# A change to a kernel

A Trainium2 kernel in Tile. Each change is traced through the code before it is run; then its result is given, and at the end why.

## The inputs

From the reference program:

~~~python
kernel_name = 'mk_metaformer_d2_conv_nchw256_62c28a'
~~~

The reference program's inputs, by name, type and shape:

~~~text
x: float32 [8, 256, 32, 32]
L0_conv_ln_w: float32 [256]
L0_conv_ln_b: float32 [256]
L0_conv_W_in: float32 [256, 1024]
L0_conv_conv_w: float32 [512, 4]
L0_conv_conv_b: float32 [512]
L0_conv_W_x: float32 [512, 48]
L0_conv_W_dt: float32 [16, 512]
L0_conv_b_dt: float32 [512]
L0_conv_A_log: float32 [512, 16]
L0_conv_Dp: float32 [512]
L0_conv_W_out: float32 [512, 256]
L0_ffn_gate_w: float32 [256, 8]
L0_ffn_gate_b: float32 [8]
L0_ffn_W1: float32 [8, 256, 512]
L0_ffn_b1: float32 [8, 512]
L0_ffn_W2: float32 [8, 512, 256]
L0_ffn_b2: float32 [8, 256]
L1_conv_w_hw: float32 [32, 1, 3, 3]
L1_conv_b_hw: float32 [32]
L1_conv_w_w: float32 [32, 1, 1, 11]
L1_conv_b_w: float32 [32]
L1_conv_w_h: float32 [32, 1, 11, 1]
L1_conv_b_h: float32 [32]
L1_conv_ln_g: float32 [32]
L1_conv_ln_b: float32 [32]
L1_conv_in_proj_w: float32 [128, 32]
L1_conv_conv1d_w: float32 [64, 1, 4]
L1_conv_conv1d_b: float32 [64]
L1_conv_x_proj_w: float32 [34, 64]
L1_conv_dt_proj_w: float32 [64, 2]
L1_conv_dt_proj_b: float32 [64]
L1_conv_A_log: float32 [64, 16]
L1_conv_D: float32 [64]
L1_conv_out_proj_w: float32 [32, 64]
L1_ffn_attention_mask: float32 [8, 1, 1, 4096]
L1_ffn_wr: float32 [256, 1]
L1_ffn_br: float32 [1]
L1_ffn_w1: float32 [256, 1024]
L1_ffn_b1: float32 [1024]
L1_ffn_w2: float32 [1024, 256]
L1_ffn_b2: float32 [256]
~~~

## The kernel

This version passes the check below. Parts that the changes do not touch are left out, as marked.

~~~python
import heapq
from contextlib import ExitStack
import concourse.bass as bass
import concourse.tile as tile
from concourse import mybir
from concourse._compat import with_exitstack
from concourse.masks import make_identity
F32 = mybir.dt.float32
BF16 = mybir.dt.bfloat16
AF = mybir.ActivationFunctionType
ALU = mybir.AluOpType
AX = mybir.AxisListType
PSUM = bass.MemoryType.PSUM
DRAM = bass.MemoryType.DRAM
P = 128
B, C, L = 8, 256, 1024
N = 512
# ... lines 18 to 20 left out
E, HE = 8, 512
# ... lines 22 to 25 left out
NB = 16
NI = NB // 2
SB = 256
# ... lines 29 to 32 left out
UNIT_AT = [16, 48, 80, 112, 144, 176, 208, 240, 272, 304, 336, 368, 400, 432, 480, 512]
PLAN = [
    dict(put=7.03, experts=(180, 8.0), combine=(398, 2.34), taps=(471, 4.1), mamba=464, assemble=(496, 1.41), ranks=503, ffn=(532, 3.84), finish=(661, 2.76)),
    dict(put=4.68, experts=(357, 7.81), combine=(505, 1.12), taps=(550, 1.2), mamba=551, assemble=(563, 2.31), ranks=626, ffn=(745, 3.84), finish=(768, 4.5)),
    dict(put=5.28, experts=(465, 5), combine=(562, 2.94), taps=(619, 4.15), mamba=643, assemble=(689, 1.88), ranks=695, ffn=(808, 1.69), finish=(862, 4.62)),
# ... lines 38 to 43 stand in the diff
TAPS_B = [(0, 0)] + [(d, 0) for d in range(-5, 6) if d]
class Ctx:
    def __init__(self, tc):
        self.tc, self.nc, self.n = tc, tc.nc, 0
    def t(self, pool, shape, tag, dt=F32, bufs=None):
        self.n += 1
        return pool.tile(list(shape), dt, tag=tag, name=f"{tag}_{self.n}", bufs=bufs)
PE, ACT, DVE, POOL, SP = "PE", "ACT", "DVE", "POOL", "SP"
ENGINES = (PE, ACT, DVE, POOL, SP)
HOP = 0.08
# ... lines 54 to 58 left out
class Buf:
    def __init__(self, pool, line=None):
        self.pool, self.v, self.slot, self.left, self.last = pool, None, None, 0, 0.0
        self.line = line
        self.writers, self.readers, self.first = [], [], (float("inf"), 0)
        pool.bufs.append(self)
    def preset(self, tile):
        self.first, self.v, self.slot = (-1, 0), tile, 0
        self.pool.free.remove((0.0, 0))
        self.pool.taken += 1
        self.pool.handed += 1
        self.pool.out += 1
class Line:
    def __init__(self):
        self.bufs = []
    def begin(self):
# ... lines 75 to 81 stand in the diff
    def has(self, n, buf):
# ... lines 83 to 95 stand in the diff
        heir, make = self.heir
        new = 100 + len(heir.got)
        heir.got[new] = lambda: make(slot)
        heir.most, heir.late = heir.most + 1, (heir.late[0], heir.late[1] + 1)
        heir.free.append((at, new))
    def start(self):
        self.bufs.sort(key=lambda b: b.first)
# ... lines 103 to 110 stand in the diff
        self.out += 1
        if buf.line is not None:
            self.queue.remove(buf)
class Step:
    def __init__(self, engine, us, prio, run, table, lat, bufs, fresh):
        self.engine, self.us, self.prio, self.run, self.table, self.lat = engine, us, prio, run, table, lat
        self.bufs, self.fresh = bufs, fresh
        self.needs, self.then, self.waits, self.end = set(), [], 0, 0.0
        self.scan, self.opens = False, None
class Flow:
    def __init__(self, table):
        self.steps, self.table, self.warm = [], table, None
    def step(self, engine, us, prio, run, reads=(), writes=(), fills=(), claims=(), table=None, lat=0.0, scan=False):
        bufs = list(dict.fromkeys([*reads, *writes, *fills, *claims]))
        fresh = list(dict.fromkeys([*writes, *fills, *claims]))
        s = Step(engine, us * (PACE if engine == PE else 1.0), prio, run, table, lat, bufs, fresh)
        for b in fresh:
            b.first = min(b.first, (prio, len(self.steps)))
        s.scan = scan
        for b in reads:
            assert b.writers or b.slot is not None, "read before it is written"
            s.needs.update(b.writers)
        for b in writes:
            s.needs.update(b.writers, b.readers)
        for b in reads:
            b.readers.append(s)
        for b in (*writes, *fills):
            b.writers.append(s)
        for b in bufs:
            b.left += 1
        self.steps.append(s)
        return s
    def dma(self, prio, kb, run, reads=(), writes=(), fills=(), claims=(), us=0.4):
        return self.step(SP, us, prio, run, reads, writes, fills, claims, lat=3.4 + kb / 250)
    def run(self):
# ... lines 146 to 153 left out
        for pool in {b.pool for s in self.steps for b in s.bufs}:
# ... lines 155 to 158 left out
        scans = [(s.prio, s.n, s) for s in self.steps if s.scan]
        heapq.heapify(scans)
        left = len(self.steps)
        def earliest(s):
            at = now[s.engine]
            for d in s.needs:
                at = max(at, d.end + ((DRAIN if d.engine == PE else 0.0) + HOP if d.engine != s.engine or d.lat else 0.0))
            taken = {}
            for b in s.fresh:
                if b.v is None:
# ... lines 169 to 175 stand in the diff
        def choose(e, limit):
            heap, seen, able = ready[e], [], []
            while heap and len(seen) < 40 and heap[0][0] <= limit:
                seen.append(heapq.heappop(heap))
                s = seen[-1][2]
                at = earliest(s)
                if at is not None:
                    switch = s.table is not None and s.table != tables[0]
# ... lines 184 to 187 left out
            for i in able:
                if i is able[0] and i[3] <= now[e] + 0.05 or i[3] + i[4] <= able[0][3] + 0.3:
                    return i[2:]
            return able[0][2:] if able else None
        while left:
# ... lines 193 to 199 left out
            ready[s.engine].remove((s.prio, s.n, s))
            heapq.heapify(ready[s.engine])
            for b in s.fresh:
                if b.v is None:
                    b.pool.take(b)
            if s.opens is not None:
                s.opens.begin()
            if s.engine == PE and self.warm is not None and at - now[PE] > 0.7:
                self.warm(int(min((at - now[PE]) / 0.3, 8)), now[PE])
            if s.engine == ACT and s.table is not None and s.table != tables[0]:
                self.table(s.table)
                tables[0] = s.table
# ... lines 212 to 219 left out
            for b in s.bufs:
                b.left -= 1
                b.last = max(b.last, s.end)
                if not b.left:
                    b.pool.back(b.last, b.slot)
# ... lines 225 to 229 left out
def layers(g, ctx, x, a, out):
    tc, nc = g.tc, g.nc
    w = ctx.enter_context(tc.tile_pool(name="w0", bufs=1))
    p = ctx.enter_context(tc.tile_pool(name="p0", bufs=1))
    def load(shape, src, tag):
        t = g.t(w, shape, tag)
        nc.sync.dma_start(t, src)
        return t
    late_loads = []
    def load_late(shape, src, tag):
# ... lines 240 to 247 stand in the diff
    nc.vector.tensor_scalar_mul(centre[:, 1], g.mean256, -1.0)
    nc.vector.tensor_tensor(centre[:, 0], g.ident, centre[:, 1], ALU.add)
    ch = load([P, NC0, 23], a["ch0"], "ch0")
    lnw = load([P, KC, 2], a["ln0"], "ln0")
# ... lines 252 to 260 left out
    fb2 = w_dt[32:33, :C]
    late_loads.append(lambda: nc.sync.dma_start(fb2, a["fb2"]))
    w_out = g.t(w, [P, NC0, 2 * P + E], "w_out")
    w_out_src = a["W_out"].rearrange("(k p) n -> p k n", p=P)
    late_loads.append(lambda: nc.sync.dma_start(w_out[:, :, :P], w_out_src[:, :, :P]))
# ... lines 266 to 272 stand in the diff
    res = g.t(w, [P, KC, P + E], "res")
    nc.vector.tensor_copy(res[:, 0, :P], g.ident)
    nc.vector.tensor_copy(res[:, 1, E:], g.ident)
    gsum = g.t(w, [P, 1, E], "gsum")
    earlier = g.t(w, [P, P], "earlier")
# ... lines 278 to 289 left out
    nc.vector.tensor_tensor_scan(count, ones[:, :NX], ones[:, :NX], -1.0, ALU.mult, ALU.add)
    turn_of = g.t(w, [P, 1, E], "turn_of")
    nc.vector.tensor_scalar(turn_of[:, 0], count[:, :E], -1.0, float(E), ALU.mult, ALU.add)
# ... lines 293 to 309 left out
    neg_a1 = g.t(w, [P, DS], "neg_a1")
# ... lines 311 to 327 left out
    tables = {"exp": "natural_log_exp_and_others"}
    def table(name):
        if name in tables:
            nc.scalar.preload_act_table_set(tables[name])
    flow = Flow(table)
    step, dma = flow.step, flow.dma
    def tiles(tag, shape, n, dt=F32, where=None, in_order=True, **kw):
        return Pool(lambda i: g.t(p if where is None else where, shape, f"{tag}{i}", dt, 1), n, in_order, **kw)
    def x_whole(i):
        return g.t(p, [P, KC * HE + FC], f"x{i}", bufs=1)
# ... lines 338 to 348 stand in the diff
        "xn": tiles("xn", [P, KC, N + 2], 1),
        "tail": tiles("tail", [P, NC0, 3], 1),
        "pre": tiles("pre", [P, 3 + N], 2),
        "xs0": tiles("xs0_", wide2, 1), "xs1": tiles("xs1_", wide2, 1),
        "sz0": tiles("sz0_", wide2, 1), "sz1": tiles("sz1_", wide2, 1),
# ... lines 354 to 356 left out
        "rows": tiles("rows", [4 * DS, N], 4, where=g.dram),
        "bc": tiles("bc", wide2, 4),
        "dbu": tiles("dbu", wide2, 6, free=shared, late=(PLAN[0]["taps"][0] - 8, 4)),
        "state": tiles("state", [P, NC0, DS], 2),
        "raw": tiles("raw", [P, N // P, E], 2),
        "mv": tiles("mv", [P, N // P, 2], 2),
        "bn": tiles("bn", [P, 2, 6], 2, in_order=False),
        "xo": tiles("xo", [P, 2, C], 3, in_order=False),
        "gx": tiles("gx", [P, NB, C], 4, where=g.dram),
# ... lines 366 to 372 left out
        "xg": tiles("xg", [P, 2, C], 2, in_order=False),
        "slots_y": tiles("slots_y", [NX * SB, C], 2, where=g.dram),
        "xb": tiles("xb", [P, 2, C], 2, in_order=False),
        "we": tiles("we", [P, KC * HE + FC], 3, in_order=False),
        "xbt": tiles("xbt", [P, KC, SB], 1, in_order=False),
        "hid": tiles("hid", [P, FC, SB], 2, in_order=False),
        "ys": tiles("ys", [P, 2, C], 2, in_order=False),
        "wdiag": tiles("wdiag", [P, 2, P], 2, in_order=False),
        "xc": tiles("xc", [P, 2, C], 3, in_order=False),
    }
    pool["x"].left_to(pool["we"], x_whole)
    for name, heir in (("xs1", "dbu"), ("dt1", "bc"), ("sz1", "bc")):
        pool[name].left_to(pool[heir], pool[name].make)
    pool["dtx1"].left_to(pool["xg"], lambda i: pool["dtx1"].make(i)[:, :, :C])
    readers = {"x": [[] for _ in slots_x], "t": [[] for _ in slots_t]}
    pool["token"] = Pool(lambda i: i, 8, in_order=False)
    pool["slots_x"] = Pool(lambda i: i, len(slots_x))
    pool["slots_t"] = Pool(lambda i: i, len(slots_t))
    def buf(name, line=None):
        b = Buf(pool[name], line)
        if line is not None:
            line.bufs.append(b)
        return b
    last_put = [False]
    def gpsimd(us, prio, run, reads=(), writes=(), fills=(), lat=0.0, scan=False):
        def go():
            last_put[0] = False
            run()
        return step(POOL, us, prio, go, reads, writes, fills, lat=lat, scan=scan)
    def banks(n=1):
        return [buf("mm") for _ in range(n)]
    still = g.t(w, [P, P], "still", BF16)
    nc.gpsimd.memset(still, 0.0)
    wide = still.unsqueeze(1).to_broadcast([P, N // P, P])
    live = [None]
    def warm(n, now):
        if live[0] is not None:
            for _ in range(n):
                nc.tensor.matmul(live[0].v[:, 0], still, wide, start=False, stop=False)
        elif pool["y"].free and pool["y"].free[0][0] < now:
            t = pool["y"].make(0)
# ... lines 414 to 418 left out
    def other_weights(prio):
# ... lines 420 to 424 left out
        dma(prio, 1500, loads, writes=[loaded], us=9.0)
# ... lines 426 to 444 left out
        def rest():
# ... lines 446 to 449 left out
            nc.vector.tensor_copy(bias1, t.v[:, 40:42])
            nc.vector.tensor_reduce(wsum1, ch1[:, COL_CONV : COL_CONV + 4], AX.X, ALU.add)
            nc.vector.scalar_tensor_tensor(
                bias1[:, 0:1], bias1[:, 0:1], wsum1, ch1[:, COL_CB : COL_CB + 1], ALU.mult, ALU.add
            )
# ... lines 455 to 461 stand in the diff
            neg_a1, ch1[:, COL_A : COL_A + DS], AF.Exp), [loaded], [weights], table="exp")
        step(DVE, 3.0, prio + 2, rest, [loaded, t, w_xm, taps1], [weights])
    def clear_slots(prio):
        zero = buf("xg")
        cols = SB * C // P
        gpsimd(0.4, prio, lambda: nc.gpsimd.memset(zero.v, 0.0), writes=[zero])
        for i in range(len(slots_x)):
            for at in range(0, NX, 4):
                m = min(4, NX - at)
                def clear(i=i, at=at, m=m):
                    to = slots_x[i].rearrange("(p r) c -> p (r c)", p=P)[:, at * cols : (at + m) * cols]
                    readers["x"][i].append(nc.sync.dma_start(
                        to.rearrange("p (m r) -> p m r", m=m),
                        zero.v.rearrange("p h c -> p (h c)").unsqueeze(1).to_broadcast([P, m, cols])).ins)
# ... lines 476 to 478 left out
        b, hf = u["b"], u["hf"]
# ... lines 480 to 485 left out
    def norm(i, prio):
        u = units[i]
        hf = u["hf"]
# ... lines 489 to 498 left out
        def rstd():
            r = sq.v[:, :N]
            nc.scalar.activation(r, var.v, AF.Ln, bias=g.eps_vim, scale=1.0 + 1e-5)
            nc.scalar.activation(r, r, AF.Exp, scale=-0.5)
        def scaled(k):
            nc.vector.scalar_tensor_tensor(xn.v[:, k, :N], xc[k].v, lnw[:, k, 0:1], sq.v[:, :N], ALU.mult, ALU.mult)
# ... lines 505 to 508 left out
        step(ACT, 1.3, prio + 1.5, rstd, [var], [sq], table="exp")
        for k in range(KC):
            step(DVE, 0.74, prio + 2, lambda k=k: scaled(k), [xc[k], sq], fills=[xn])
        def shifted():
            for k in range(KC):
                nc.gpsimd.tensor_scalar(xn.v[:, k, :N], xn.v[:, k, :N], lnw[:, k, 1:2], None, ALU.add)
        gpsimd(1.2, prio + 2.2, shifted, [], [xn])
    def project(i, cp, z, prio):
        u = units[i]
        hf = u["hf"]
        name = ("sz" if z else "xs") + str(cp)
        dst = u[name] = buf(name)
        xn = u["xn"]
        if not z and hf == 0 and cp == 0:
            u["tail"] = buf("tail")
        if z:
            for n in range(2):
                (t,) = banks()
                def gates(t=t, n=n):
                    for h in range(2):
                        at = (2 * n + h) * P
                        for k in range(KC):
                            nc.tensor.matmul(
                                t.v[:, h * C : (h + 1) * C], xn.v[:, k, at : at + P], w_z[:, k, cp * C : (cp + 1) * C],
# ... lines 533 to 540 left out
                step(ACT, 0.65, prio + 2, silu, [t], fills=[dst], table="silu")
            return
        for n in range(2):
            c = 2 * cp + n
# ... lines 545 to 551 left out
            step(ACT, 0.6, prio + n + 0.2, lambda t=t, pre=pre: nc.scalar.copy(pre.v[:, 3:], t.v), [t], fills=[pre])
# ... lines 553 to 566 left out
            step(ACT, 0.7, prio + 2, lambda n=n, tc_=tc_, c=c: nc.scalar.activation(
                dst.v[:, n], tc_.v, AF.Silu, bias=ch[:, c, COL_CB : COL_CB + 1]), [tc_], fills=[dst], table="silu")
    def rows_of(i, prio):
# ... lines 570 to 573 left out
        def product(cp):
            for c in (2 * cp, 2 * cp + 1):
                nc.tensor.matmul(t.v[: 4 * DS], w_x[:, c], u[f"xs{cp}"].v[:, c % 2], start=c == 0, stop=c == NC0 - 1)
        for cp in range(2):
            step(PE, 1.8, prio, lambda cp=cp: product(cp), [u[f"xs{cp}"]], [t], claims=[dbl])
# ... lines 579 to 585 stand in the diff
            step(PE, 0.9, prio, lambda n=n, left=left, right=right: nc.tensor.matmul(
                v[n].v, left, right(), start=True, stop=True), [made], [v[n]], claims=[*v, l, dts])
            step(ACT, 0.6, prio + 0.5, lambda n=n: nc.scalar.activation(l.v[:, n * N : (n + 1) * N], v[n].v, AF.Abs), [v[n]], fills=[l])
            if not soon:
                step(ACT, 0.6, prio + 0.6, lambda n=n: nc.scalar.activation(dts.v[:, n], v[n].v, AF.Relu), [v[n]], fills=[dts])
        step(ACT, 1.1, prio + 1, lambda: nc.scalar.activation(l.v, l.v, AF.Exp, scale=-1.0), [], [l], table="exp")
        step(ACT, 1.15, prio + 1, lambda: nc.scalar.activation(l.v, l.v, AF.Ln, bias=g.one), [], [l], table="exp")
        if soon:
            for n in range(2):
                step(DVE, 0.72, prio + 1.5, lambda n=n: nc.vector.scalar_tensor_tensor(
                    dts.v[:, n], v[n].v, 0.0, l.v[:, n * N : (n + 1) * N], ALU.max, ALU.add), [v[n], l], fills=[dts])
        else:
# ... lines 598 to 603 stand in the diff
        dbl = u["dbl"]
# ... lines 605 to 611 stand in the diff
        for k in range(N // P):
            nc.tensor.matmul(
                y.v[:, n, k * P : (k + 1) * P], src[:, k * P : (k + 1) * P], g.ident,
                start=start and k == 0, stop=stop and k == N // P - 1, is_transpose=True,
            )
    def scan_pair(prio, dts, dtxs, n, bt, ct, y, scales, initial, last, stop, paired, turned=False):
# ... lines 618 to 635 stand in the diff
        def sums():
            if stop and n == 0:
                live[0] = None
            for j in range(1 if paired else 2):
                if turned:
                    turned_onto(y, n, dbu.v[:, j], False, stop and (paired or j == 1))
                    continue
                nc.tensor.matmul(
                    y.v[:, n], g.ident, dbu.v[:, j], start=False, stop=stop and (paired or j == 1)
                )
        step(PE, (0.45 if turned else 0.9) * (1 if paired else 2), prio + 2.5, sums, [dbu], [y], scan=True)
    def start_y(y, skips, xs, prio):
        def go(n):
            nc.tensor.matmul(y.v[:, n], skips[n], xs.v[:, n], start=True, stop=False)
            if n == 0:
                live[0] = y
        for n in range(2):
            step(PE, 0.9, prio, lambda n=n: go(n), [xs], fills=[y])
    def start_turned(y, xs, cp, prio):
        own = buf("dbu")
        def scaled():
            for n in range(2):
                c = 2 * cp + n
                nc.gpsimd.tensor_scalar(own.v[:, n], xs.v[:, n], ch[:, c, COL_D : COL_D + 1], None, ALU.mult)
# ... lines 660 to 663 left out
        gpsimd(1.2, prio, scaled, [xs], [own])
        for n in range(2):
            step(PE, 0.45, prio, lambda n=n: go(n), [own], fills=[y])
    def turn_back(sz, prio):
# ... lines 668 to 673 left out
        for n in range(2):
            step(ACT, 0.6, prio + 0.2, lambda n=n: nc.scalar.copy(sz.v[:, n], t[n].v), [t[n]], [sz])
    def end_y(y, sz, prio):
        for n in range(2):
            step(DVE, 0.72, prio, lambda n=n: nc.vector.tensor_tensor(
                sz.v[:, n], sz.v[:, n], y.v[:, n], ALU.mult), [y], [sz])
    def scan_unit(i, pos):
        u = units[i]
        if u["hf"] == 0:
            u["state"] = buf("state")
        else:
            u["state"] = units[i - 1]["state"]
        state = u["state"]
        for cp in range(2):
            y = buf("y")
            start_turned(y, u[f"xs{cp}"], cp, pos + DS * cp)
            for sp in range(DS // 2):
                at = pos + DS * cp + 2 * sp
                both = buf("bc"), buf("bc")
                for j in range(2):
                    row = j * DS + 2 * sp
                    dma(at - 6, 512, lambda j=j, row=row, both=both: nc.sync.dma_start(
                        both[j].v, u["rows"].v[row : row + 2].partition_broadcast(P)), [u["rows"]], [both[j]])
                for n in range(2):
                    c = 2 * cp + n
                    scan_pair(
# ... lines 700 to 706 stand in the diff
            turn_back(u[f"sz{cp}"], pos + DS * (cp + 1) + 0.5)
    def small_rstd(mv, rstd, shift, eps, prio, made, fill):
        step(ACT, 0.5, prio, lambda: (
            nc.scalar.activation(rstd(), mv()[:, :, 1:2], AF.Ln, bias=eps),
            nc.scalar.activation(rstd(), rstd(), AF.Exp, scale=-0.5)), made, fills=fill[:1], table="exp")
        def product():
            nc.gpsimd.tensor_tensor(shift(), mv()[:, :, 0:1], rstd(), ALU.mult)
            nc.gpsimd.tensor_scalar(shift(), shift(), -1.0, None, ALU.mult)
        gpsimd(0.3, prio, product, [*made, fill[0]], fills=fill[1:])
    def tokens(i, prio):
# ... lines 717 to 725 left out
        for j in range(nb):
# ... lines 727 to 747 left out
            step(DVE, 0.17, now + 0.5, lambda po=po, j=j: nc.vector.tensor_copy(
# ... lines 749 to 754 left out
        gpsimd(0.2, now - 1, lambda: nc.gpsimd.tensor_scalar(mv.v[:, :, 0:1], mv.v[:, :, 0:1], -1.0 / C, None, ALU.mult), [], [mv])
# ... lines 756 to 761 left out
        step(ACT, 0.5, now, lambda: (
            nc.scalar.activation(rstd.v[:, blks], mv.v[:, :, 1:2], AF.Ln, bias=g.eps5, scale=1.0 / C),
            nc.scalar.activation(rstd.v[:, blks], rstd.v[:, blks], AF.Exp, scale=-0.5)), [mv], fills=[rstd], table="exp")
        gpsimd(0.2, now, lambda: nc.gpsimd.tensor_tensor(
            shift.v[:, blks], mv.v[:, :, 0:1], rstd.v[:, blks], ALU.mult), [mv, rstd], fills=[shift])
        def gate():
            lg = grp["logits"].v[:, blks]
            wide = [P, nb, E]
            nc.gpsimd.tensor_tensor(raw.v, raw.v, grp["rstd"].v[:, blks].to_broadcast(wide), ALU.mult)
            nc.gpsimd.tensor_tensor(lg, gsum.to_broadcast(wide), grp["shift"].v[:, blks].to_broadcast(wide), ALU.mult)
            nc.gpsimd.tensor_tensor(lg, lg, raw.v, ALU.add)
            nc.gpsimd.tensor_tensor(lg, lg, gate_b.unsqueeze(1).to_broadcast(wide), ALU.add)
        gpsimd(0.8, now, gate, [grp["rstd"], grp["shift"]], [raw], [grp["logits"]])
    def route(n, prio):
# ... lines 776 to 789 left out
        def softmax2():
            tot = small([P, NB, 1], 0)
            nc.vector.tensor_reduce(tot, lg.v, AX.X, ALU.add)
            nc.vector.reciprocal(tot, tot)
            nc.vector.tensor_tensor(lg.v, lg.v, tot.to_broadcast(wide), ALU.mult)
        def sels():
            return [small(wide, 384 + 128 * i) for i in range(3)]
        def choose(i):
            left, one, same = small(wide, 128), small([P, NB, 1], 0), small(wide, 256)
            sel, sel1, sel2 = sels()
            if i:
                nc.vector.scalar_tensor_tensor(left, sel1, -2.0, lg.v, ALU.mult, ALU.add)
# ... lines 802 to 804 left out
            nc.vector.tensor_tensor(same, same, turn_of.to_broadcast(wide), ALU.mult)
            nc.vector.tensor_reduce(one, same, AX.X, ALU.max)
            nc.vector.tensor_tensor(to, same, one.to_broadcast(wide), ALU.is_equal)
            if i:
                nc.vector.tensor_tensor(sel, sel1, sel2, ALU.add)
# ... lines 810 to 814 left out
        def sums():
# ... lines 816 to 818 left out
            nc.vector.tensor_tensor_scan(
                upto.rearrange("p e j -> p (e j)"), carry.rearrange("p e j -> p (e j)"),
                per_block.rearrange("p e j -> p (e j)"), 0.0, ALU.mult, ALU.add,
# ... lines 822 to 825 left out
            slot = small(wide, 768)
            nc.vector.tensor_tensor(
                slot, upto.rearrange("p e j -> p j e"), pt.v[:, :P].rearrange("p (j e) -> p j e", e=E), ALU.add
            )
        expert = grp["expert"] = buf("expert")
        def ends():
            most = NB * P // SB
            parts = small([P, E, most], 0)
            nc.vector.tensor_scalar(parts, count[:, :most].unsqueeze(1).to_broadcast([P, E, most]), float(SB), None, ALU.mult)
            nc.vector.tensor_tensor(parts, small([P, E, 1], 896).to_broadcast([P, E, most]), parts, ALU.is_gt)
            blocks = small([P, E], 904)
            nc.vector.tensor_reduce(blocks.unsqueeze(2), parts, AX.X, ALU.add)
            end = small([P, E], 912)
            nc.vector.tensor_tensor_scan(end, ones[:, :E], blocks, 0.0, ALU.mult, ALU.add)
        def ends2():
            end, blocks = small([P, E], 912), small([P, E], 904)
            of = small([P, NX, E], 0)
            nc.vector.tensor_tensor(
                of, end.unsqueeze(1).to_broadcast([P, NX, E]), count[:, :NX].unsqueeze(2).to_broadcast([P, NX, E]), ALU.is_le
            )
            ef = small([P, NX], 256)
            nc.vector.tensor_reduce(ef.unsqueeze(2), of, AX.X, ALU.add)
# ... lines 848 to 850 left out
            slot = small(wide, 768)
# ... lines 852 to 898 left out
        step(POOL, 1.4, prio, run, sources, fills=[slots], lat=3.0)
# ... lines 900 to 907 left out
        dma(prio, 256, run, [slots], [xb]).opens = line
# ... lines 909 to 930 left out
        at = []
# ... lines 932 to 940 left out
    def turn(xb, line, prio):
# ... lines 942 to 948 left out
        step(PE, 0.7, prio, go, [xb], [t], claims=[xbt])
# ... lines 950 to 969 left out
    def second(hid, we, prio, extra=None):
# ... lines 971 to 1001 left out
    def acc_tile(i):
        return pool["dbu"].tile(i).rearrange("p a n -> p (a n)").rearrange("p (h w) -> p h w", h=32)
# ... lines 1004 to 1019 left out
    def combine(n, prio, each):
# ... lines 1021 to 1024 left out
        for m in range(NI):
            j, i = m // 2 * 2, m % 2
            two = slice(j, j + 2)
# ... lines 1028 to 1032 left out
            late = n >= 2
            for h in range(2):
                blk = i * NI + j + h
                ys, ds = buf("ys", line), None if late else buf("wdiag", line)
                for q in range(2):
                    idx, wt = grp[f"slot{q}"], grp[f"weight{q}"]
# ... lines 1039 to 1042 left out
                    if not late:
                        step(ACT, 0.4, now - 1, lambda q=q, ds=ds, wt=wt, blk=blk: nc.scalar.activation(
                            ds.v[:, q], g.ident, AF.Copy, scale=wt.v[:, blk]), [wt], fills=[ds])
                def product(h=h, blk=blk, ys=ys, ds=ds, xc=xc, t=t):
                    rows = slice(32 * (blk // 4), 32 * (blk // 4) + 32)
                    at = t.v[:, h * C : (h + 1) * C]
                    if ds is not None:
# ... lines 1050 to 1052 left out
                    nc.tensor.matmul(at, grp["cwt"].v[rows], b2[rows, blk % 4], start=ds is None, stop=True)
                def weighted(h=h, blk=blk, ys=ys, xo=xo, t=t):
                    nc.vector.scalar_tensor_tensor(
                        xo.v[:, h], ys.v[:, 0], grp["weight0"].v[:, blk], t.v[:, h * C : (h + 1) * C], ALU.mult, ALU.add
                    )
                    nc.vector.scalar_tensor_tensor(
                        xo.v[:, h], ys.v[:, 1], grp["weight1"].v[:, blk], xo.v[:, h], ALU.mult, ALU.add
                    )
                if late:
                    step(PE, 0.5, now, product, [grp["cwt"], xc], fills=[t], claims=[xo])
                    step(DVE, 1.2, now + 0.2, weighted, [ys, t, grp["weight0"], grp["weight1"]], fills=[xo])
# ... lines 1064 to 1066 left out
            if late:
                step(DVE, 0.9, now + 0.3, lambda xo=xo, xc=xc: nc.vector.tensor_tensor(
                    xo.v, xo.v, xc.v, ALU.add), [xc], [xo])
            else:
                step(ACT, 0.6, now + 0.3, lambda xo=xo, t=t: nc.scalar.copy(
                    xo.v, t.v.rearrange("p (h c) -> p h c", h=2)), [t], [xo])
            dma(now + 0.5, 256, lambda xo=xo, two=two, i=i: nc.sync.dma_start(x1.v[:, two, i], xo.v), [xo], fills=[x1])
# ... lines 1074 to 1078 left out
            step(DVE, 1.1, now + 0.5, stats, [xo], [bn], [mv])
            small_rstd(lambda two=two, i=i: mv.v[:, two, i], lambda two=two, i=i: rs.v[:, two, i, 0:1],
                       lambda two=two, i=i: rs.v[:, two, i, 1:2], g.eps6, now + 0.7, [mv], [rs, rs])
            if i == 0:
                xz = buf("xz")
            for h in range(2):
                step(ACT, 0.4, now + 0.8, lambda h=h, i=i, xz=xz, xo=xo, j=j: nc.scalar.activation(
                    xz.v[:, h].rearrange("p (q i c) -> p i q c", q=4, i=2)[:, i],
                    xo.v[:, h, P:].rearrange("p (q c) -> p q c", q=4),
                    AF.Identity, bias=rs.v[:, j + h, i, 1:2], scale=rs.v[:, j + h, i, 0:1]), [xo, rs], fills=[xz])
            if i:
# ... lines 1090 to 1096 left out
                def evict(k, tz=tz, h0=4 * j):
                    src = tz.v[:, k * 2 * P : (k + 1) * 2 * P].rearrange("p (h w) -> p h w", w=32)
                    dst = pad_a[:, 1 + h0 : 9 + h0, 5:37] if k == 0 else pad_b[:, 5 + h0 : 13 + h0]
                    nc.scalar.copy(dst, src)
                for k in range(2):
                    step(ACT, 0.4, now + 1, lambda k=k, f=evict: f(k), [tz], fills=[(at_a, at_b)[k]])
    def taps_of(n, prio, each):
        grp = groups[n]
        acc_a, acc_b = grp["acc_a"], grp["acc_b"] = buf("acc_a"), buf("acc_b")
        for k, (acc, at, taps, scale, m) in enumerate(
            [(acc_a, grp["pad_a"], TAPS_A, taps_a, P), (acc_b, grp["pad_b"], TAPS_B, taps_b, DI1)]
        ):
            for i, (dy, dx) in enumerate(taps):
                def go(i=i, dy=dy, dx=dx, acc=acc, scale=scale, m=m, k=k, taps=taps):
# ... lines 1111 to 1114 left out
                    if i == 0:
                        nc.scalar.activation(acc.v[:m], src, AF.Identity, bias=scale[:, len(taps) :], scale=scale[:, 0:1])
                    else:
                        nc.vector.scalar_tensor_tensor(acc.v[:m], src, scale[:, i : i + 1], acc.v[:m], ALU.mult, ALU.add)
                now = prio + each * (i + k * len(TAPS_A))
                step(DVE if i else ACT, 1.7, now, go, [at], [acc])
    def mamba_in(n, prio, prio_z):
# ... lines 1122 to 1126 left out
        step(DVE, 1.25, prio, lambda: nc.vector.transpose(
            mt.v[:m], pad_b[DI1:, 5:37].rearrange("p h w -> p (h w)")), [grp["pad_b"]], [mt])
        xc, var = banks(2), banks(2)
        for hf in range(2):
# ... lines 1131 to 1138 left out
            def rstd(hf=hf, cols=cols):
                r = sq.v[:m, cols]
                nc.scalar.activation(r, var[hf].v[:m], AF.Ln, bias=g.eps5[:m])
                nc.scalar.activation(r, r, AF.Exp, scale=-0.5)
            step(ACT, 1.3, prio + 2, rstd, [var[hf]], [sq], table="exp")
            def scaled(hf=hf, cols=cols):
                def by_token(t):
                    return t.rearrange("p (h c) -> p h c", c=32)
                nc.vector.scalar_tensor_tensor(
                    tokens_in(slice(3, 3 + L)).rearrange("p (c h) -> p h c", h=32)[:, 16 * hf : 16 * hf + 16],
                    by_token(xc[hf].v[:m]), lnw1[:, 0:1], by_token(sq.v[:m, cols]), ALU.mult, ALU.mult,
                )
            step(DVE, 1.0, prio + 2.5, scaled, [xc[hf], sq], fills=[xn])
        gpsimd(0.2, prio + 2, lambda: nc.gpsimd.tensor_copy(tokens_in(slice(3)), edge1), fills=[xn])
        xs, sz = grp["xs"], grp["sz"] = buf("xs0"), buf("sz0")
        dts, dtxs = grp["dt"], grp["dtx"] = buf("dt0"), buf("dtx0")
        rows, parts = [], []
        for hf in range(2):
# ... lines 1157 to 1162 left out
            step(PE, 3.6, prio + 3, conv, [xn], [t], claims=[xs])
            step(ACT, 0.7, prio + 4, lambda hf=hf, t=t: nc.scalar.activation(
                xs.v[:, hf], t.v, AF.Silu, bias=bias1[:, 0:1]), [t], fills=[xs], table="silu")
        for hf in range(2):
# ... lines 1167 to 1169 left out
            step(ACT, 0.7, prio_z + 1, lambda hf=hf, t=t: nc.scalar.activation(
                sz.v[:, hf], t.v, AF.Silu, bias=bias1[:, 1:2]), [t], fills=[sz], table="silu")
        for hf in range(2):
            (t,) = banks()
            dbl, rw = buf("dbl"), buf("rows")
            m6 = 6 * DS
            step(PE, 0.9, prio + 4.5, lambda hf=hf, t=t: nc.tensor.matmul(
                t.v[:m6], w_x1, xs.v[:, hf], start=True, stop=True), [xs], [t], claims=[dbl])
            step(ACT, 0.6, prio + 5, lambda t=t, dbl=dbl: nc.scalar.activation(
                dbl.v[:m6], t.v[:m6], AF.Identity, bias=g.ident[:m6, 4:5]), [t], [dbl])
# ... lines 1180 to 1186 stand in the diff
        state, y = buf("state1"), buf("y")
        start_y(y, [skip1, skip1], grp["xs"], pos)
        for sp in range(DS // 2):
            for hf in range(2):
                both = buf("bc"), buf("bc")
                for j in range(2):
                    def fetch(j=j, hf=hf, sp=sp, both=both):
                        at = j * DS + 2 * sp
                        rows = grp["rows"][hf].v.rearrange("(i m) n -> i m n", i=2)[:, at : at + 2]
                        nc.sync.dma_start(both[j].v.rearrange("p s n -> p (s n)"), rows.rearrange(
                            "i s n -> i (s n)").unsqueeze(0).to_broadcast([DI1, 2, 2 * N]))
                    dma(pos + 2 * sp + hf - 6, 512, fetch, [grp["rows"][hf]], [both[j]])
                scan_pair(
# ... lines 1200 to 1206 stand in the diff
    def mamba_out(n, prio):
        grp = groups[n]
        om, m = buf("sq"), 2 * GC
        for hf in range(2):
            (t,) = banks()
            step(PE, 0.9, prio, lambda hf=hf, t=t: nc.tensor.matmul(
                t.v[:m], w_out1, grp["sz"].v[:, hf], start=True, stop=True), [grp["sz"]], [t], claims=[om])
            step(ACT, 0.6, prio + 0.5, lambda hf=hf, t=t: nc.scalar.copy(
# ... lines 1215 to 1217 left out
        step(DVE, 1.25, prio + 1, lambda: nc.vector.transpose(
            acc.v[DI1:].rearrange("p h w -> p (h w)"), om.v[:m]), [om], fills=[acc])
    def assemble(n, prio, each):
# ... lines 1221 to 1223 left out
        step(DVE, 0.2, prio - 1, lambda: nc.vector.tensor_scalar(
            rs.v[:, :, :, 2:3], rs.v[:, :, :, 0:1], 1.0, None, ALU.add), [], [rs])
        for j in range(NI):
# ... lines 1227 to 1233 left out
            def added(xc=xc, t=t):
                at = xc.v[:, :, P:].rearrange("p i (q c) -> p q i c", q=4)
                nc.vector.tensor_tensor(at, t.v[:, : 2 * P].rearrange("p (q i c) -> p q i c", q=4, i=2), at, ALU.add)
            step(DVE, 0.45, now + 0.5, added, [t, xc], fills=[xc])
            for i in range(2):
                step(ACT, 0.4, now, lambda i=i, j=j, xc=xc: nc.scalar.activation(
                    xc.v[:, i, :P], xc.v[:, i, :P], AF.Identity, bias=rs.v[:, j, i, 1:2], scale=rs.v[:, j, i, 2:3]),
# ... lines 1241 to 1243 left out
            def stats(xc=xc, bn=bn, junk=junk, j=j):
# ... lines 1245 to 1249 left out
                for i in range(2):
                    at = i * NI + j
                    nc.vector.scalar_tensor_tensor(
                        junk.v[:, :C], xc.v[:, i], 1.0, wr, ALU.mult, ALU.mult, accum_out=tok.v[:, 2, at]
                    )
            step(DVE, 1.0, now + 0.7, stats, [xc], [bn, junk], [tok])
    def ranks(n, prio):
# ... lines 1257 to 1259 left out
        step(ACT, 0.5, prio, lambda: (
            nc.scalar.activation(col[3](), col[1](), AF.Ln, bias=g.eps5),
            nc.scalar.activation(col[3](), col[3](), AF.Exp, scale=-0.5)), [], [tok], table="exp")
        def weights():
            nc.vector.scalar_tensor_tensor(col[4](), col[0](), -1.0, col[3](), ALU.mult, ALU.mult)
            nc.vector.tensor_tensor(col[5](), col[2](), col[3](), ALU.mult)
            nc.vector.scalar_tensor_tensor(col[5](), col[4](), wr_sum, col[5](), ALU.mult, ALU.add)
            nc.vector.tensor_scalar(col[5](), col[5](), br, None, ALU.add)
            nc.vector.tensor_scalar(col[6](), col[3](), 1.0, None, ALU.add)
        step(DVE, 0.9, prio + 0.2, weights, [], [tok])
        slot = grp["slot_t"] = buf("slot_t")
        for i in range(2):
            now = prio + 1 + 6 * i
            r, junk = buf("ranks"), buf("junk")
            step(DVE, 0.1, now, lambda r=r: nc.vector.memset(r.v, 0.0), [], [r])
            for hf in range(2):
# ... lines 1276 to 1283 left out
                for k in range(NI):
                    def beaten(k=k, i=i, hf=hf, t=t, r=r, junk=junk):
                        mine = tok.v[:, 5, i * NI + k]
                        cut = min(max(k * P - hf * N, 0), N)
                        if cut:
                            col = 2 if cut < N else hf
                            nc.vector.tensor_scalar(
                                junk.v[:, :cut], t.v[:, :cut], mine, None, ALU.is_ge, ALU.add,
                                accum_out=r.v[:, k, col : col + 1],
                            )
                        if cut < N:
                            nc.vector.tensor_scalar(
                                junk.v[:, cut:], t.v[:, cut:], mine, None, ALU.is_gt, ALU.add,
                                accum_out=r.v[:, k, hf : hf + 1],
                            )
                        if k // 4 == hf:
                            own = slice(k % 4 * P, (k % 4 + 1) * P)
                            nc.vector.scalar_tensor_tensor(
                                junk.v[:, :P], t.v[:, own], mine, later, ALU.is_equal, ALU.mult,
                                accum_out=r.v[:, k, 3:4],
                            )
                    step(DVE, 1.1 if k // 4 == hf else 0.7, now + 2 * hf + 0.2 * k, beaten, [t, tok], [junk, r])
            def order(i=i, r=r):
                blks = slice(i * NI, (i + 1) * NI)
                rank = r.v[:, :, 4:5]
                nc.vector.tensor_reduce(rank, r.v[:, :, :4], AX.X, ALU.add)
                flat = r.v[:, :, 4]
                nc.vector.tensor_copy(slot.v[:, 0, blks], flat)
                nc.vector.tensor_scalar(slot.v[:, 1, blks], flat, float(TOP), None, ALU.min)
                nc.vector.scalar_tensor_tensor(
                    tok.v[:, 7, blks], rank, TOP - 0.5, tok.v[:, 5, blks], ALU.is_lt, ALU.mult
                )
            step(DVE, 0.8, now + 4, order, [], [r, slot, tok])
    def feed_forward(n, prio, each):
        grp = groups[n]
        tok, slot = grp["tok"], grp["slot_t"]
        slots = [buf("slots_t") for _ in range(2)]
        for i in range(2):
            for j2 in range(NI // 2):
                xg = buf("xg")
                now = prio + each * (0.5 * j2 + 2 * i)
                dma(now - 2, 256, lambda xg=xg, i=i, j2=j2: nc.sync.dma_start(
                    xg.v, grp["x2"].v[:, i, 2 * j2 : 2 * j2 + 2]), [grp["x2"], slot], [xg])
                for h in range(2):
                    at = i * NI + 2 * j2 + h
                    step(ACT, 0.59, now, lambda xg=xg, h=h, at=at: nc.scalar.activation(
                        xg.v[:, h], xg.v[:, h], AF.Identity, bias=tok.v[:, 4, at], scale=tok.v[:, 3, at]),
                        [tok, xg], fills=[xg])
                for h in range(2):
                    at = i * NI + 2 * j2 + h
                    put("t", slots_t, slots[i], lambda at=at: slot.v[:, 0, at : at + 1],
                        lambda xg=xg, h=h: xg.v[:, h], grp, now + 0.5, f"toks{n}_{i}", [xg, slot])
        grp["y2"] = [buf("y2") for _ in range(2)]
        for i in range(2):
            for b in range(2):
                now = prio + each * (4 + 2 * (2 * i + b))
                xb, line = get_rows("t", slots_t, slots[i], b, grp, f"toks{n}_{i}", now - 4)
                xbt = turn(xb, line, now - 1)
                yb = buf("xo")
                for half in range(2):
# ... lines 1344 to 1346 left out
                    def add(o=o, yb=yb, half=half):
                        ov = o.v.rearrange("p (h c) -> p h c", h=2)
                        if half:
                            nc.vector.tensor_tensor(yb.v, yb.v, ov, ALU.add)
# ... lines 1351 to 1354 left out
    def finish(n, prio, each):
        grp = groups[n]
        tok, slot = grp["tok"], grp["slot_t"]
# ... lines 1358 to 1393 left out
        for cp in range(2):
# ... lines 1395 to 1398 left out
        for cp in range(2):
# ... lines 1400 to 1433 left out
def kernel_body(ctx: ExitStack, tc: tile.TileContext, a: dict, out: bass.AP):
# ... lines 1435 to 1438 left out
    g.psum = ctx.enter_context(tc.tile_pool(name="ps0", bufs=1, space=PSUM))
# ... lines 1440 to 1553 left out
~~~

## The check

Each version is built for the chip and then run in the instruction-level simulator with its race detector on. The run must end, and the outputs must be finite and agree with the reference within bounds. A version can fail by a data race, a semaphore race, a deadlock, NaN or inf, wrong values, a read of memory that it has not written, or a refusal by the build. The simulator fills memory that was never written with NaN and refuses most reads of bytes that still belong to an earlier tile. Tile gives a tile its slot at its first write; tiles of one tag take their slots in the order in which the code first writes them, while other ready work may be reordered; a deadlock over slots is found when the kernel is built.

## Change 1, to the kernel above

~~~diff
--- before.py
+++ after.py
@@ -38,6 +38,8 @@
     dict(put=2.65, experts=(593, 4), combine=(692, 0.33), taps=(755, 1.54), mamba=775, assemble=(786, 0.43), ranks=793, ffn=(857, 1.8), finish=(881, 3.07)),
 ]
 WARM = True
+PAIRS = 2
+FAR = 1e30
 LATE = 560
 COL_CONV, COL_A, COL_CB, COL_DT, COL_D = 0, 4, 20, 21, 22
 TAPS_A = [(0, 0)] + [(0, d) for d in range(-5, 6) if d] + [(r, d) for r in (-1, 1) for d in (-1, 0, 1)]
@@ -75,7 +77,8 @@
         for b in self.bufs:
             b.pool.queue.append(b)
 class Pool:
-    def __init__(self, make, n, in_order=True, free=None, late=None):
+    def __init__(self, make, n, in_order=True, free=None, late=None, pairs=None):
+        self.pairs = pairs
         self.make, self.free, self.in_order = make, [(0.0, i) for i in range(n)] if free is None else free, in_order
         self.bufs, self.queue, self.taken, self.out, self.most, self.late = [], [], 0, 0, n, late or (float("inf"), n)
         self.heir, self.got, self.handed = None, {}, 0
@@ -83,13 +86,23 @@
         most = self.late[1] if buf.first[0] >= self.late[0] else self.most
         if buf.line is not None and self.queue[:1] != [buf]:
             return False
-        return len(self.free) >= n and self.out + n <= most and buf.turn < self.taken + n
+        return len(self.choices()) >= n and self.out + n <= most and buf.turn < self.taken + n
+    def choices(self):
+        if self.pairs is None:
+            return sorted(self.free)
+        at = {slot: time for time, slot in self.free}
+        if self.pairs:
+            return sorted((max(at[k], at[k + 1]), k // 2) for k in at if k % 2 == 0 and k + 1 in at)
+        return [i[1:] for i in sorted((slot ^ 1 in at, time, slot) for time, slot in self.free)]
     def left_to(self, heir, make):
         self.heir = heir, make
     def tile(self, slot):
         return self.got[slot]() if slot in self.got else self.make(slot)
     def back(self, at, slot):
         self.out -= 1
+        if self.pairs:
+            self.free.extend([(at, 2 * slot), (at, 2 * slot + 1)])
+            return
         if self.heir is None or self.handed < len(self.bufs):
             self.free.append((at, slot))
             return
@@ -103,8 +116,12 @@
         for n, b in enumerate(self.bufs):
             b.turn = n if self.in_order else 0
     def take(self, buf):
-        slot = min(self.free)
-        self.free.remove(slot)
+        slot = self.choices()[0]
+        if self.pairs:
+            for i in [i for i in self.free if i[1] // 2 == slot[1]]:
+                self.free.remove(i)
+        else:
+            self.free.remove(slot)
         buf.slot, buf.v = slot[1], self.tile(slot[1])
         self.handed += 1
         self.taken += self.in_order
@@ -169,7 +186,7 @@
                     k = taken[b.pool] = taken.get(b.pool, 0) + 1
                     if not b.pool.has(k, b):
                         return None
-                    at = max(at, sorted(b.pool.free)[k - 1][0] + HOP)
+                    at = max(at, max(i[0] for i in b.pool.choices()[:k]) + HOP)
             if s.engine == SP and len(flying) >= QUEUE:
                 at = max(at, sorted(flying)[-QUEUE])
             return at
@@ -240,8 +257,6 @@
         t = g.t(w, shape, tag)
         late_loads.append(lambda: nc.sync.dma_start(t, src))
         return t
-    def setup_ps():
-        return g.t(g.psum, [P, N], "mm0", bufs=1)
     x_first = g.t(p, [P, KC * HE + FC], "x0", bufs=1)[:, : KC * N].rearrange("p (k n) -> p k n", k=KC)
     nc.sync.dma_start(x_first, x[0].rearrange("(k p) h w -> p k (h w)", p=P)[:, :, :N])
     centre = g.t(w, [P, 2, P], "centre")
@@ -266,7 +281,7 @@
     late_loads.append(lambda: nc.sync.dma_start(w_out[:, :, P + E :], w_out_src[:, :, P:]))
     neg_a = g.t(w, [P, NC0, DS], "neg_a")
     nc.scalar.activation(neg_a, ch[:, :, COL_A : COL_A + DS], AF.Exp)
-    nc.vector.tensor_scalar_mul(neg_a, neg_a, -1.0)
+    nc.vector.tensor_scalar(neg_a, neg_a, -1.0, -1e-27, ALU.mult, ALU.min)
     gate_w = load_late([P, KC, E], a["gate_w"].rearrange("(k p) e -> p k e", p=P), "gate_w")
     gate_b = load_late([P, E], a["gate_b"].partition_broadcast(P), "gate_b")
     b2 = load_late([P, 4, C], a["b2"], "b2")
@@ -338,11 +353,12 @@
     def x_tile(i):
         return x_whole(i)[:, : KC * N].rearrange("p (k n) -> p k n", k=KC)
     free = [(0.0, i) for i in range(6)]
+    twos = [g.t(g.psum, [P, 2, N], f"two{i}") for i in range(3)]
     wide2 = [P, 2, N]
     shared = [(0.0, i) for i in range(6)]
     pool = {
-        "mm": tiles("mm", [P, N], 4, where=g.psum, in_order=False, free=free, late=(LATE, 5)),
-        "da": tiles("mm", [P, N], 3, where=g.psum, free=free),
+        "mm": Pool(lambda i: twos[i // 2][:, i % 2], 4, in_order=False, free=free, late=(LATE, 5), pairs=False),
+        "da": Pool(lambda i: twos[i], PAIRS, free=free, pairs=True),
         "y": tiles("y", wide2, 1, where=g.psum),
         "x": Pool(x_tile, 2),
         "sq": tiles("sq", [P, 2 * N], 2),
@@ -455,7 +471,7 @@
             nc.vector.tensor_scalar(edge1, lnw1[:, 1:2].to_broadcast([2 * GC, 3]), -1.0, None, ALU.mult)
             nc.vector.tensor_tensor(w_tap1, taps(), xm().unsqueeze(1).to_broadcast([2 * GC, 4, P]), ALU.mult)
             nc.vector.tensor_reduce(wr_sum, wr, AX.X, ALU.add)
-            nc.vector.tensor_scalar_mul(neg_a1, neg_a1, -1.0)
+            nc.vector.tensor_scalar(neg_a1, neg_a1, -1.0, -1e-27, ALU.mult, ALU.min)
             nc.vector.tensor_scalar_mul(skip1, g.ident, ch1[:, COL_D : COL_D + 1])
         step(PE, 5.0, prio + 1, products, [loaded, w_out_t, w_xm], [t])
         step(ACT, 0.25, prio + 1, lambda: nc.scalar.activation(
@@ -579,7 +595,7 @@
         step(ACT, 0.6, prio + 0.5, lambda: nc.scalar.activation(
             dbl.v[: 4 * DS], t.v[: 4 * DS], AF.Identity, bias=g.ident[: 4 * DS, DR0 : DR0 + 1]), [t], [dbl])
         dma(prio + 0.5, 64, lambda: nc.sync.dma_start(rows.v[: 2 * DS], dbl.v[2 * DS : 4 * DS]), [dbl], [rows])
-    def delta(parts, dts, dtxs, xs, prio, soon=False):
+    def delta(parts, dts, dtxs, xs, prio, soon=False, heads=()):
         v, l = banks(2), buf("sq")
         for n in range(2):
             left, right, made = parts[n]
@@ -598,6 +614,8 @@
             gpsimd(2.4, prio + 1.5, lambda: nc.gpsimd.tensor_tensor(
                 dts.v.rearrange("p n t -> p (n t)"), dts.v.rearrange("p n t -> p (n t)"), l.v, ALU.add), [l], [dts])
         gpsimd(2.4, prio + 2, lambda: nc.gpsimd.tensor_tensor(dtxs.v, dts.v, xs.v, ALU.mult), [dts, xs], [dtxs])
+        for n in heads:
+            gpsimd(0.1, prio + 2.1, lambda n=n: nc.gpsimd.memset(dts.v[:, n, :1], FAR), [], [dts])
     def dt_of(i, cp, prio):
         u = units[i]
         dts, dtxs = u[f"dt{cp}"], u[f"dtx{cp}"] = buf(f"dt{cp}"), buf(f"dtx{cp}")
@@ -605,7 +623,7 @@
         parts = [
             (w_dt[: DR0 + 1, c * P : (c + 1) * P], lambda: dbl.v[: DR0 + 1], dbl) for c in (2 * cp, 2 * cp + 1)
         ]
-        delta(parts, dts, dtxs, u[f"xs{cp}"], prio, soon=i == 0)
+        delta(parts, dts, dtxs, u[f"xs{cp}"], prio, i == 0, () if u["hf"] else range(2))
     def paired(i, sp):
         return (sp + 1) * PAIRED[i] // (DS // 2) > sp * PAIRED[i] // (DS // 2)
     def turned_onto(y, n, src, start, stop):
@@ -618,18 +636,21 @@
         dbu = buf("dbu")
         gpsimd(2.45, prio, lambda: nc.gpsimd.tensor_tensor(
             dbu.v, dtxs.v[:, n : n + 1].to_broadcast(wide2), bt.v, ALU.mult), [dtxs, bt], [dbu], scan=True)
+        h = buf("da")
         for j in range(2):
-            h = buf("da")
-            step(ACT, 0.69, prio, lambda j=j, h=h: nc.scalar.activation(
-                h.v, dts.v[:, n], AF.Exp, scale=scales(j)), [dts], [h], table="exp", scan=True)
-            at = [] if initial is None else [initial[0]]
-            step(DVE, 1.25, prio, lambda j=j, h=h: nc.vector.tensor_tensor_scan(
-                h.v, h.v, dbu.v[:, j], 0.0 if initial is None else initial[1](j), ALU.mult, ALU.add),
-                [dbu, *at], [h], scan=True)
-            if last is not None:
-                step(ACT, 0.19, prio, lambda j=j, h=h: nc.scalar.copy(last[1](j), h.v[:, N - 1 :]), [h], fills=[last[0]])
-            step(DVE, 0.68, prio, lambda j=j, h=h: nc.vector.tensor_tensor(
-                dbu.v[:, j], h.v, ct.v[:, j], ALU.mult), [h, ct], [dbu], scan=True)
+            step(ACT, 0.69, prio, lambda j=j: nc.scalar.activation(
+                h.v[:, j], dts.v[:, n], AF.Exp, scale=scales(j)), [dts], fills=[h], table="exp", scan=True)
+            if initial is not None:
+                step(DVE, 1.25, prio, lambda j=j: nc.vector.tensor_tensor_scan(
+                    h.v[:, j], h.v[:, j], dbu.v[:, j], initial[1](j), ALU.mult, ALU.add),
+                    [dbu, initial[0]], [h], scan=True)
+        if initial is None:
+            step(DVE, 2.32, prio, lambda: nc.vector.tensor_tensor_scan(
+                h.v.rearrange("p s n -> p (s n)"), h.v.rearrange("p s n -> p (s n)"),
+                dbu.v.rearrange("p s n -> p (s n)"), 0.0, ALU.mult, ALU.add), [dbu], [h], scan=True)
+        if last is not None:
+            step(ACT, 0.19, prio, lambda: nc.scalar.copy(last[1](), h.v[:, :, N - 1 :]), [h], fills=[last[0]])
+        step(DVE, 1.22, prio, lambda: nc.vector.tensor_tensor(dbu.v, h.v, ct.v, ALU.mult), [h, ct], [dbu], scan=True)
         if paired:
             gpsimd(1.3, prio + 2.3, lambda: nc.gpsimd.tensor_tensor(
                 dbu.v[:, 0], dbu.v[:, 0], dbu.v[:, 1], ALU.add), [], [dbu])
@@ -700,7 +721,7 @@
                         at + n, u[f"dt{cp}"], u[f"dtx{cp}"], n, *both, y,
                         lambda j, c=c, sp=sp: neg_a[:, c, 2 * sp + j : 2 * sp + j + 1],
                         (state, lambda j, c=c, sp=sp: state.v[:, c, 2 * sp + j : 2 * sp + j + 1]) if u["hf"] else None,
-                        None if u["hf"] else (state, lambda j, c=c, sp=sp: state.v[:, c, 2 * sp + j : 2 * sp + j + 1]),
+                        None if u["hf"] else (state, lambda c=c, sp=sp: state.v[:, c, 2 * sp : 2 * sp + 2].unsqueeze(2)),
                         sp == DS // 2 - 1, paired(i, sp), True,
                     )
             end_y(y, u[f"sz{cp}"], pos + DS * (cp + 1))
@@ -1180,7 +1201,7 @@
             dma(prio + 5, 128, lambda dbl=dbl, rw=rw: nc.sync.dma_start(rw.v, dbl.v[2 * DS : m6]), [dbl], [rw])
             rows.append(rw)
             parts.append((w_dt1, lambda dbl=dbl: dbl.v[:5], dbl))
-        delta(parts, dts, dtxs, xs, prio + 5)
+        delta(parts, dts, dtxs, xs, prio + 5, heads=(0,))
         grp["rows"] = rows
     def mamba_scan(n, pos):
         grp = groups[n]
@@ -1200,7 +1221,7 @@
                     pos + 2 * sp + hf, grp["dt"], grp["dtx"], hf, *both, y,
                     lambda j, sp=sp: neg_a1[:, 2 * sp + j : 2 * sp + j + 1],
                     (state, lambda j, sp=sp: state.v[:, 2 * sp + j : 2 * sp + j + 1]) if hf else None,
-                    None if hf else (state, lambda j, sp=sp: state.v[:, 2 * sp + j : 2 * sp + j + 1]),
+                    None if hf else (state, lambda sp=sp: state.v[:, 2 * sp : 2 * sp + 2].unsqueeze(2)),
                     sp == DS // 2 - 1, paired(len(units) + n, sp),
                 )
         end_y(y, grp["sz"], pos + DS)
~~~

### Trace

**Step 1. The hunks in order.**
- New constants `PAIRS = 2`, `FAR = 1e30`.
- `Pool` gains `pairs` and `choices()`. `has`, `back`, `take` and `earliest` go through them.
- `setup_ps` (PSUM tag `mm0`) is removed.
- `neg_a` gets a second op, `min` with -1e-27. `neg_a1` gets the same later.
- Three PSUM tiles `two0..2` of [128, 2, 512] replace tags `mm0..5`. "mm" hands out halves and "da" hands out whole tiles, over one shared `free` list of 6.
- `delta` takes `heads` and memsets `dts.v[:, n, :1]` to `FAR`. `dt_of` and the mamba call pass `heads`.
- `scan_pair` takes one two-bank `h`. With no initial state it runs one 1024-long scan, and one copy and one product cover both states.
- The `last` lambdas return [128, 2, 1] slices.

**Step 2. PSUM space.** Before: `mm0..mm5` at one bank each, plus `y0` of [P, 2, N] at 2 banks, giving 8. After: 3 × 2 + 2 = 8. N = 512 fp32 is 2048 bytes, so each half is exactly one bank and no matmul output in `twos[i // 2][:, i % 2]` crosses a bank. `g.t` passes `bufs=None`, so the pool's `bufs=1` applies. The total is exactly full, with nothing over.

**Step 3. Does anything still need `setup_ps` or tag `mm0`?** No printed line calls it. Many setup lines are left out, so a caller there cannot be excluded; the printed lines show none.

**Step 4. Pool arithmetic, by hand.** At the start `free` is (0,0)..(0,5). For "da", `choices` gives (0,0), (0,1), (0,2). `take` picks (0,0) and removes every entry with `i[1] // 2 == 0`, so slots 0 and 1 go, and `self.tile(0)` is `twos[0]`. For "mm" the keys are (True, 0.0, slot) for 2..5. `i[1:]` is (0.0, 2), the same tuple as stored, so `self.free.remove(slot)` finds it. The next mm key for slot 3 is (False, 0.0, 3) and sorts first, which keeps `twos[2]` whole. On return, da's `back(at, 0)` extends with slots 0 and 1, and mm's `back` appends its own slot because `heir` is None. With `pairs=None`, `sorted(free)[0]` equals the old `min`, and heir slots of 100 and above are only met there.

When a step takes two mm banks, the second choice may differ from the estimate in `earliest`. That alters a predicted time, and through it perhaps the order in which steps are picked; what keeps the data safe in any such order is Tile's dependencies.

**Step 5. Can the pools starve each other?** da holds at most 2 pairs, 4 banks, leaving 2 for mm; before, 3 da banks left 3. A holder of `h` waits for `dbu`, `bt`, `ct` and the state. `rows` and `dts` both come from `dbl`, whose bank has been read by then. The state comes from an earlier `h` in the in-order pool. The longest chain is `dbu` → `sums` → `y` → `end_y` → `sz`, and `sz` comes through an mm bank in `project`. For a stall, the two remaining banks would have to be held by a step that itself wants more mm banks (`mamba_in` uses `banks(2), banks(2)`), while `sz` is still missing. The start of `run` and the priorities of `project` are not fully printed, so this stays a small possibility, not a shown fault. `PAIRS = 2` also leaves one tile outside da.

**Step 6. Persistent tiles.** Each mm use was a fresh tile; now all uses share three long-lived tiles. Does a new matmul still wait for the previous reader? Yes: accesses to one tile are tracked as RAW, WAR and WAW, and same-bank pairs of engines within a tensor are serialised. ACT writing `h.v[:, 1]` while DVE scans `h.v[:, 0]` uses two different banks. The Trainium skill's PSUM page says different banks run clean together. The ACT copy of `h.v[:, :, N - 1 :]` and the DVE product both read both banks; that pair was present per bank before, and within one tensor the bank tracker orders it. No slot release remains for these tiles to deadlock on.

**Step 7. Are the operands legal?** The long scan has in0 and out in PSUM and in1 = `dbu` in SBUF. The product has one PSUM input, `h`, with `ct` in SBUF. The PSUM page allows VectorE at most one tensor input from PSUM, and that holds. A step into the next 2 KiB bank on the same partition is the documented behaviour for VectorE and ScalarE, so [p, 1024] over two banks reads what is meant. All writes are fp32. The `FAR` memset is GpSimd on SBUF. The copy shapes are [128, 2, 1] on both sides.

**Step 8. Flow dependencies inside `scan_pair`.** exp j=0 and j=1 use `fills=[h]`; whichever runs first takes the pair. Long scan: `writes=[h]` needs both exps, both appended before it. With an initial state, scan 0 needs exp 0; scan 1 needs exp 0, scan 0 and exp 1. Copy and product list `h` in reads, so they need every writer. The product writes `dbu` after the scans that read it. No edge is missing.

**Step 9. The reset between states.** The long scan carries `state = h * state + dbu`. At element 512 (first of j=1), h = exp(neg_a × 1e30). With neg_a ≤ -1e-27 the argument is ≤ -1000, so h is 0 and the state becomes exactly `dbu[512]`. At neg_a = -16 the argument is -1.6e31, finite in fp32. 0 times a finite state is 0, so no NaN arises. At element 0 the old decay multiplied an initial 0.0, so the changed value does not matter. Ends at 511 and 1023 are the two saved states.

**Step 10. Is `FAR` placed late enough and only where wanted?** `dtxs = dts * xs` lists `dts` in reads. The memset lists `[dts]` in writes, so it needs all writers and readers, that product included. If it ran first, `dbu` would hold 1e30 × x; the `needs.update(b.writers, b.readers)` line closes it. Scan exps read `dts`, and the memset is in its writers. Trips: i with hf=0 marks n = 0 and 1, both scanned with initial None. hf=1 passes `()`, and there the per-state initial is used, so the first decay must be true. Mamba marks n=0 only; hf=1 takes its initial from `state`. All cases match. The argument order in `dt_of` is `prio, i == 0, heads`, as in the signature.

**Step 11. The clamp.** `tensor_scalar(neg_a, neg_a, -1.0, -1e-27, mult, min)` gives min(-exp(A), -1e-27), unchanged for ordinary A.

**Step 12. Weighing.** No certain fault appears. The riskiest new access is the 1024-long scan over two banks with the `FAR` head; the dependency of the memset on the readers of `dts` and the clamp close it. What remains is a stall over shared banks when the scheduler runs, or an unseen caller of `setup_ps`. The forecast is that the version passes.

Verdict before the run: it passes the check (chance of passing: 82 in 100).

### Result

The version passed the check.

## Why change 1 passed

A near version produced NaN or inf:

~~~text
NonfiniteError: dt.float32@dt0_0_80_315_set:[[1024, 128], [1, 512]]_scaled_and_biased has 128 nonfinite elements, 0.1953125%
~~~

From that version to this one:

~~~diff
--- before.py
+++ after.py
@@ -40,5 +40,5 @@
 WARM = True
 PAIRS = 2
-FAR = 3e38
+FAR = 1e30
 LATE = 560
 COL_CONV, COL_A, COL_CB, COL_DT, COL_D = 0, 4, 20, 21, 22
@@ -282,5 +282,5 @@
     neg_a = g.t(w, [P, NC0, DS], "neg_a")
     nc.scalar.activation(neg_a, ch[:, :, COL_A : COL_A + DS], AF.Exp)
-    nc.vector.tensor_scalar(neg_a, neg_a, -1.0, -1e-30, ALU.mult, ALU.min)
+    nc.vector.tensor_scalar(neg_a, neg_a, -1.0, -1e-27, ALU.mult, ALU.min)
     gate_w = load_late([P, KC, E], a["gate_w"].rearrange("(k p) e -> p k e", p=P), "gate_w")
     gate_b = load_late([P, E], a["gate_b"].partition_broadcast(P), "gate_b")
@@ -472,5 +472,5 @@
             nc.vector.tensor_tensor(w_tap1, taps(), xm().unsqueeze(1).to_broadcast([2 * GC, 4, P]), ALU.mult)
             nc.vector.tensor_reduce(wr_sum, wr, AX.X, ALU.add)
-            nc.vector.tensor_scalar(neg_a1, neg_a1, -1.0, -1e-30, ALU.mult, ALU.min)
+            nc.vector.tensor_scalar(neg_a1, neg_a1, -1.0, -1e-27, ALU.mult, ALU.min)
             nc.vector.tensor_scalar_mul(skip1, g.ident, ch1[:, COL_D : COL_D + 1])
         step(PE, 5.0, prio + 1, products, [loaded, w_out_t, w_xm], [t])
~~~

The rule comes from the message and code: the checker rejects a non-finite `scaled_and_biased`, that is, the product an activation forms before Exp. The long scan joins two states in one run, so element 512 needs a decay of exactly 0. That comes from `memset(dts.v[:, n, :1], FAR)` followed by `AF.Exp, scale=scales(j)`.

The product must be finite and still far below zero. The near version had `FAR = 3e38`. The largest fp32 number is about 3.4e38, so any scale beyond about -1.13 gives -inf. The message names a `dt0` tile, pattern [1024, 128], [1, 512]: 65536 elements, of which 128 are non-finite, as many as there are partitions. The count fits the memset head column; the message does not say which element, so that is likely.

`FAR = 1e30` stays finite up to a scale of about 3.4e8. The clamp moves with it: 1e30 × 1e-27 = 1000, so exp gives 0. Keeping -1e-30 with 1e30 would allow an argument of -1, a decay of about 0.37 (not run).

The Trainium skill's ScalarE page gives Exp of -Inf as 0, so the near version's overflow alone would likely do no harm on a chip (not run there).

The trace in hindsight. The forecast was right. Step 9 decided it: it bounds the product on both sides, at most -1000 at the clamp and "-1.6e31, finite in fp32" at -16; both recount. Step 10 closes where the head is written and that the `dtxs` product reads `dts` first.



The -16 is an assumed value; no printed line gives it. Steps 3 and 5 left two doubts over unseen lines, a caller of `setup_ps` and a stall over the shared banks; the pass settles both for this build. Step 12 named no second fault as certain.

To carry over. Where a sentinel value is multiplied by a per-channel scale before Exp to force a zero, check the product at both ends of the scale: finite at the largest magnitude, and far enough below zero at the clamp.
